# One PSUM tensor over all eight banks; product-key score columns extended into the next bank so the pick is one instruction per head, with the layer-2 result columns moved

A Trainium2 kernel in raw Bass, reviewed for correctness before it was run.

## The reference

~~~python
import numpy as np
import jax
import jax.numpy as jnp
def _softmax(x, axis=-1):
    return jax.nn.softmax(x, axis=axis)
def _gelu(x):
    return jax.nn.gelu(x, approximate=True)
def _silu(x):
    return jax.nn.silu(x)
def _sigmoid(x):
    return jax.nn.sigmoid(x)
def _layernorm(x, axis=-1, eps=1e-05):
    m = jnp.mean(x, axis=axis, keepdims=True)
    v = jnp.var(x, axis=axis, keepdims=True)
    return (x - m) / jnp.sqrt(v + eps)
def _scatter_add(tgt, idx, src, axis=0):
    return tgt.at[idx].add(src)
def _segment_sum(src, seg, n):
    return jax.ops.segment_sum(src, seg, n)
kernel_name = 'mk_xattn_ffn_d2_seqx_r8_f35d84'
def setup_inputs(seed: int=0):
    np.random.seed(seed)
    _w = jnp.asarray
    def _rec_inputs():
        import jax
        import jax.numpy as jnp
        _rk = jax.random.key(seed)
        x = -0.0005207 + 1.001 * jax.random.normal(jax.random.fold_in(_rk, 1), (32, 128, 128), jnp.float32)
        _lenS = 128 - jax.random.randint(jax.random.fold_in(_rk, 7), (32,), 0, max(1, 128 // 4) + 1, jnp.int32)
        _lenS2 = 77 - jax.random.randint(jax.random.fold_in(_rk, 8), (32,), 0, max(1, 77 // 4) + 1, jnp.int32)
        _ctx_1024P = jax.random.normal(jax.random.fold_in(_rk, 11), (32, 16, 128), jnp.float32)
        _ctx_1024c = jax.random.dirichlet(jax.random.fold_in(_rk, 511), 0.3 * jnp.ones((16,), jnp.float32), (32, 77))
        _ctx_1024t = jnp.einsum('bsk,bkd->bsd', _ctx_1024c, _ctx_1024P)
        _ctx_1024t = _ctx_1024t * jax.lax.rsqrt(jnp.mean(jnp.square(_ctx_1024t)) + 1e-12) * 0.953939
        ctx_1024 = 2.81802e-05 + 1.00001 * (_ctx_1024t + 0.3 * jax.random.normal(jax.random.fold_in(_rk, 611), (32, 77, 128), jnp.float32))
        return (x, ctx_1024)
    x, ctx_1024 = _rec_inputs()
    def _L0_xattn_setup():
        import jax, jax.numpy as jnp
        import numpy as np
        E = 128
        H = 16
        D = E // H
        key = jax.random.key(seed)
        ks = jax.random.split(key, 12)
        B, Tq, Tk = (2, 128, 1024)
        s = 0.02
        return {'hidden_states': jax.random.normal(ks[0], (B, Tq, E), jnp.float32), 'key_value_states': jax.random.normal(ks[1], (B, Tk, E), jnp.float32), 'Wq': jax.random.normal(ks[2], (E, E), jnp.float32) * s, 'bq': jnp.zeros((E,), jnp.float32), 'Wk': jax.random.normal(ks[3], (E, E), jnp.float32) * s, 'bk': jnp.zeros((E,), jnp.float32), 'Wv': jax.random.normal(ks[4], (E, E), jnp.float32) * s, 'bv': jnp.zeros((E,), jnp.float32), 'Wo': jax.random.normal(ks[5], (E, E), jnp.float32) * s, 'bo': jnp.zeros((E,), jnp.float32), 'stride': 16}
    _L0_xattn_all = _L0_xattn_setup()
    _L0_xattn_in = {k: v for k, v in _L0_xattn_all.items() if k in ('Wq', 'bq', 'Wk', 'bk', 'Wv', 'bv', 'Wo', 'bo')}
    del _L0_xattn_all
    def _L0_ffn_setup():
        import jax, jax.numpy as jnp
        import numpy as np
        key = jax.random.key(seed)
        k1, k2, k3, k4 = jax.random.split(key, 4)
        B, T, M = (4, 256, 128)
        E, F = (16, 512)
        x = jax.random.normal(k1, (B, T, M), dtype=jnp.float32) * 0.02
        Wg = jax.random.normal(k2, (M, E), dtype=jnp.float32) * 0.02
        w1 = jax.random.normal(k3, (E, M, F), dtype=jnp.float32) * 0.02
        w2 = jax.random.normal(k4, (E, F, M), dtype=jnp.float32) * 0.02
        return {'x': x, 'Wg': Wg, 'w1': w1, 'w2': w2}
    _L0_ffn_all = _L0_ffn_setup()
    _L0_ffn_in = {k: v for k, v in _L0_ffn_all.items() if k in ('Wg', 'w1', 'w2')}
    del _L0_ffn_all
    def _L1_xattn_setup():
        import jax, jax.numpy as jnp
        import numpy as np
        B, T, D = (8, 256, 128)
        key = jax.random.key(seed)
        kq, kk, kv = jax.random.split(key, 3)
        return {'query': jax.random.normal(kq, (B, T, D), dtype=jnp.float32), 'key': jax.random.normal(kk, (B, T, D), dtype=jnp.float32), 'value': jax.random.normal(kv, (B, T, D), dtype=jnp.float32)}
    _L1_xattn_all = _L1_xattn_setup()
    _L1_xattn_in = {k: v for k, v in _L1_xattn_all.items() if k in ()}
    del _L1_xattn_all
    def _L1_ffn_setup():
        import jax, jax.numpy as jnp
        import numpy as np
        B, T, H = (2, 256, 128)
        I = 512
        HEADS = 4
        RET = 128
        NUM_EXPERTS = 512
        NUM_KEYS = 64
        K = 8
        key = jax.random.key(seed)
        ks = jax.random.split(key, 7)
        return {'hidden_states': jax.random.normal(ks[0], (B, T, H), jnp.float32), 'W_up': jax.random.normal(ks[1], (I, H), jnp.float32) * 0.02, 'W_down': jax.random.normal(ks[2], (H, I), jnp.float32) * 0.02, 'W_q': jax.random.normal(ks[3], (HEADS * RET, H), jnp.float32) * 0.02, 'keys': jax.random.normal(ks[4], (HEADS, NUM_KEYS, 2, RET // 2), jnp.float32) * 0.02, 'down_embed': jax.random.normal(ks[5], (NUM_EXPERTS, H), jnp.float32) * 0.02, 'up_embed': jax.random.normal(ks[6], (NUM_EXPERTS, H), jnp.float32) * 0.02}
    _L1_ffn_all = _L1_ffn_setup()
    _L1_ffn_in = {k: v for k, v in _L1_ffn_all.items() if k in ('W_up', 'W_down', 'W_q', 'keys', 'down_embed', 'up_embed')}
    del _L1_ffn_all
    return {'x': x, 'ctx_1024': ctx_1024, 'L0_xattn_Wq': _L0_xattn_in['Wq'], 'L0_xattn_bq': _L0_xattn_in['bq'], 'L0_xattn_Wk': _L0_xattn_in['Wk'], 'L0_xattn_bk': _L0_xattn_in['bk'], 'L0_xattn_Wv': _L0_xattn_in['Wv'], 'L0_xattn_bv': _L0_xattn_in['bv'], 'L0_xattn_Wo': _L0_xattn_in['Wo'], 'L0_xattn_bo': _L0_xattn_in['bo'], 'L0_ffn_Wg': _L0_ffn_in['Wg'], 'L0_ffn_w1': _L0_ffn_in['w1'], 'L0_ffn_w2': _L0_ffn_in['w2'], 'L1_ffn_W_up': _L1_ffn_in['W_up'], 'L1_ffn_W_down': _L1_ffn_in['W_down'], 'L1_ffn_W_q': _L1_ffn_in['W_q'], 'L1_ffn_keys': _L1_ffn_in['keys'], 'L1_ffn_down_embed': _L1_ffn_in['down_embed'], 'L1_ffn_up_embed': _L1_ffn_in['up_embed']}
def reference(x, ctx_1024, L0_xattn_Wq, L0_xattn_bq, L0_xattn_Wk, L0_xattn_bk, L0_xattn_Wv, L0_xattn_bv, L0_xattn_Wo, L0_xattn_bo, L0_ffn_Wg, L0_ffn_w1, L0_ffn_w2, L1_ffn_W_up, L1_ffn_W_down, L1_ffn_W_q, L1_ffn_keys, L1_ffn_down_embed, L1_ffn_up_embed):
    import jax
    import jax.numpy as jnp
    def _L0_xattn_ref(hidden_states, key_value_states, Wq, bq, Wk, bk, Wv, bv, Wo, bo, stride):
        import jax, jax.numpy as jnp
        import numpy as np
        E = 128
        H = 16
        D = E // H
        B, Tq, _ = hidden_states.shape
        Tk = key_value_states.shape[1]
        scaling = D ** (-0.5)
        Q = (hidden_states @ Wq.T + bq).reshape(B, Tq, H, D).transpose(0, 2, 1, 3)
        K = (key_value_states @ Wk.T + bk).reshape(B, Tk, H, D).transpose(0, 2, 1, 3)
        V = (key_value_states @ Wv.T + bv).reshape(B, Tk, H, D).transpose(0, 2, 1, 3)
        m = Tk // stride
        idx = jnp.arange(H)[:, None] + stride * jnp.arange(m)[None, :]
        gather = idx[None, :, :, None]
        Kg = jnp.take_along_axis(K, gather, axis=2)
        Vg = jnp.take_along_axis(V, gather, axis=2)
        scores = jnp.einsum('bhqd,bhkd->bhqk', Q, Kg) * scaling
        attn = jax.nn.softmax(scores, axis=-1)
        out = jnp.einsum('bhqk,bhkd->bhqd', attn, Vg)
        out = out.transpose(0, 2, 1, 3).reshape(B, Tq, E)
        return out @ Wo.T + bo
    def _L0_ffn_ref(x, Wg, w1, w2):
        import jax, jax.numpy as jnp
        import numpy as np
        d = x.shape[-1]
        xr = x.reshape(-1, d)
        S = xr.shape[0]
        E = Wg.shape[1]
        C = (S + E - 1) // E
        gate = jax.nn.softmax(xr @ Wg, axis=-1)
        idx = jnp.argmax(gate, axis=1)
        gates_s = jnp.take_along_axis(gate, idx[:, None], axis=1)[:, 0]
        onehot = jax.nn.one_hot(idx, E, dtype=jnp.int32)
        loc = jnp.sum((jnp.cumsum(onehot, axis=0) - 1) * onehot, axis=1)
        valid = loc < C
        loc_pad = jnp.minimum(loc, C)
        dispatched = jnp.zeros((E, C + 1, d), dtype=x.dtype).at[idx, loc_pad].set(xr)
        dispatched = dispatched[:, :C]
        h = jax.nn.relu(jnp.einsum('ecm,emf->ecf', dispatched, w1))
        expert_out = jnp.einsum('ecf,efm->ecm', h, w2)
        gathered = expert_out[idx, jnp.minimum(loc, C - 1)]
        combined = gathered * (gates_s * valid.astype(x.dtype))[:, None]
        return combined.reshape(x.shape)
    def _L1_xattn_ref(query, key, value):
        import jax, jax.numpy as jnp
        import numpy as np
        B, T, D = (8, 256, 128)
        d = query.shape[-1]
        scores = jnp.einsum('bqd,bkd->bqk', query, key) * d ** (-0.5)
        tril = jnp.tril(jnp.ones((query.shape[1], key.shape[1]), dtype=bool))
        scores = jnp.where(tril, scores, -jnp.inf)
        attn = jax.nn.softmax(scores, axis=-1)
        return jnp.einsum('bqk,bkd->bqd', attn, value)
    def _L1_ffn_ref(hidden_states, W_up, W_down, W_q, keys, down_embed, up_embed):
        import jax, jax.numpy as jnp
        import numpy as np
        B, T, H = (2, 256, 128)
        I = 512
        HEADS = 4
        RET = 128
        NUM_EXPERTS = 512
        NUM_KEYS = 64
        K = 8
        b, t, hd = hidden_states.shape
        h, nk, _, n = keys.shape
        q = jnp.einsum('btd,ed->bte', hidden_states, W_q)
        q = q.reshape(b, t, 2, h, n).transpose(2, 0, 1, 3, 4)
        sim = jnp.einsum('pbthn,hkpn->pbthk', q, keys)
        scores_xy, idx_xy = jax.lax.top_k(sim, K)
        sx, sy = (scores_xy[0], scores_xy[1])
        ix, iy = (idx_xy[0], idx_xy[1])
        all_scores = (sx[..., :, None] + sy[..., None, :]).reshape(b, t, h, K * K)
        all_idx = (ix[..., :, None] * nk + iy[..., None, :]).reshape(b, t, h, K * K)
        scores, pk = jax.lax.top_k(all_scores, K)
        indices = jnp.take_along_axis(all_idx, pk, axis=-1)
        de = down_embed[indices]
        ue = up_embed[indices]
        w = jax.nn.silu(jnp.einsum('btd,bthkd->bthk', hidden_states, de) * jax.nn.softmax(scores, axis=-1))
        experts_states = jnp.einsum('bthk,bthkd->btd', w, ue)
        dense = jnp.einsum('bti,di->btd', jax.nn.silu(jnp.einsum('btd,id->bti', hidden_states, W_up)), W_down)
        return dense + experts_states
    x = x + _L0_xattn_ref(_layernorm(x, axis=-1), ctx_1024, L0_xattn_Wq, L0_xattn_bq, L0_xattn_Wk, L0_xattn_bk, L0_xattn_Wv, L0_xattn_bv, L0_xattn_Wo, L0_xattn_bo, 16)
    x = x + _L0_ffn_ref(_layernorm(x, axis=-1), L0_ffn_Wg, L0_ffn_w1, L0_ffn_w2)
    x = x + _L1_xattn_ref(_layernorm(x, axis=-1), ctx_1024, ctx_1024)
    x = x + _L1_ffn_ref(_layernorm(x, axis=-1), L1_ffn_W_up, L1_ffn_W_down, L1_ffn_W_q, L1_ffn_keys, L1_ffn_down_embed, L1_ffn_up_embed)
    return x
_drawn_inputs = setup_inputs
def setup_inputs(seed=0):
    import zlib
    import numpy as np
    out = dict(_drawn_inputs(seed))
    spreads = {'L0_xattn_bq': (0.0, 0.8),
     'L0_xattn_bk': (0.0, 0.8),
     'L0_xattn_bv': (0.0, 0.401),
     'L0_xattn_bo': (0.0, 0.1)}
    factors = {'L0_xattn_Wq': 8.0,
     'L0_xattn_Wk': 8.0,
     'L0_ffn_Wg': 8.0,
     'L0_ffn_w1': 8.0,
     'L0_ffn_w2': 8.0,
     'L1_ffn_W_q': 8.0,
     'L1_ffn_keys': 8.0,
     'L1_ffn_down_embed': 8.0,
     'L1_ffn_up_embed': 7.226}
    for name, (base, spread) in spreads.items():
        noise = np.random.default_rng([zlib.crc32(name.encode()), seed]).standard_normal(out[name].shape)
        drawn = base * np.exp(spread * noise) if base else spread * noise
        out[name] = jnp.asarray(drawn.astype(out[name].dtype))
    for name, factor in factors.items():
        out[name] = (out[name] * factor).astype(out[name].dtype)
    return out
~~~

## The kernel before

This version passed the check below.

Parts that the change does not touch are left out, as marked.

~~~python
from contextlib import ExitStack
import numpy as np
import concourse.bass as bass
from concourse import mybir
F32 = mybir.dt.float32
BF16 = mybir.dt.bfloat16
U32 = mybir.dt.uint32
ALU = mybir.AluOpType
ACT = mybir.ActivationFunctionType
AXX = mybir.AxisListType.X
P = 128
D = 128
NT = 32
BT = 4
TT = 2 * BT
NB = NT // BT
NI = NB // 2
TK = 77
HEADS_A = 16
DH = D // HEADS_A
KJ = TK // HEADS_A
KA = KJ * HEADS_A
NE = 16
CAP = NT * P // NE
F = 512
FC = F // P
NBUF = 4
HP = 4
NK = 64
TOP = 8
PE_N = 512
XI = PE_N // NK
LATE = 4
SUMS = TOP + (TOP - 1) * LATE
DENSE = XI * NK
WIDE = DENSE + SUMS
ROOM = WIDE + SUMS
HD = 1
LAST_HEADS = (1, 2, 3, 0)
EPS = 1e-5
MASKED = -1e30
DUMP = NT * P
class Steps:
    def __init__(self, eng, sem):
        self.eng, self.sem, self.n = eng, sem, 0
    def turn(self):
        self.eng.sem_clear(self.sem)
        self.n = 0
    def mark(self, ins):
        ins.then_inc(self.sem, 1)
        self.n += 1
        return self.n
    def need(self, n):
        self.eng.wait_ge(self.sem, n)
    def __call__(self, ins):
        self.need(self.mark(ins))
def program(nc, a):
    with ExitStack() as ctx:
        def sb(name, shape, dt=F32):
            return ctx.enter_context(nc.sbuf_tensor(f"{name}_sb", shape, dt))
        def sem(name):
            return ctx.enter_context(nc.semaphore(name))
        bank = [ctx.enter_context(nc.psum_tensor(f"bank{n}", [P, 512], F32)) for n in range(8)]
        two = range(2)
        x_all = sb("x_all", [P, NT, D])
        ctx_nat = sb("ctx_nat", [TK, NT, D])
        ctx_t = sb("ctx_t", [P, NT, TK])
        ident = sb("ident", [P, P])
        head_mask = sb("head_mask", [P, KA])
        before = sb("before", [P, P], BF16)
        ones_bf = sb("ones_bf", [P, P], BF16)
        causal = sb("causal", [P, TK])
        expert_less = sb("expert_less", [P, NE])
        centre = sb("centre", [P, P])
        dump_row = sb("dump_row", [P, NT])
        minus_half = sb("minus_half", [P, TT])
        eps1 = sb("eps1", [P, 1])
        eps_d = sb("eps_d", [P, 1])
        arena = sb("arena", [P, 4, HP * ROOM])
        vv = [arena[:, p, :].rearrange("p (h w) -> p h w", h=HP) for p in two]
        pp = [arena[:, 2 + p, 0:HP * WIDE].rearrange("p (h w) -> p h w", h=HP) for p in two]
        zeros = arena[:, 2, 0:1024]
        he = [arena[:, 0, p * FC * CAP:(p + 1) * FC * CAP].rearrange("p (c s) -> p c s", c=FC) for p in two]
        xe = [arena[:, 1, b * CAP:(b + 1) * CAP].rearrange("p (s d) -> p s d", s=2) for b in range(NBUF)]
        xe_t = [arena[:, 1, (NBUF + p) * CAP:(NBUF + p + 1) * CAP] for p in two]
        ye = [arena[:, 1, (NBUF + 2 + p) * CAP:(NBUF + 3 + p) * CAP].rearrange("p (s d) -> p s d", s=2) for p in two]
        xh_t = [arena[:, 3, p * BT * P:(p + 1) * BT * P].rearrange("p (b t) -> p b t", b=BT) for p in two]
        wq = sb("wq", [P, D])
        wk_t = sb("wk_t", [P, D])
        wv_t = sb("wv_t", [P, D])
# ... lines 91 to 98 left out
        w_up_t = sb("w_up_t", [P, F])
        w_down_t = sb("w_down_t", [P, FC, D])
        down_t = sb("down_t", [P, PE_N])
        up_e = sb("up_e", [P, FC, D])
        wq1 = sb("wq1", [P, HP, D])
        keys1 = sb("keys1", [P, HP, NK])
# ... lines 105 to 135 left out
        w1 = [sb(f"w1_{b}", [P, F]) for b in range(NBUF)]
        w2 = [sb(f"w2_{b}", [P, FC, D]) for b in range(NBUF)]
        made_row = sb("made_row", [P, NT], U32)
        yg = [sb(f"yg{p}", [P, BT, D]) for p in two]
# ... lines 140 to 147 left out
        x3_t = sb("x3_t", [P, NT, P])
        first = [sb(f"first{p}", [P, HP, 3 * TOP]) for p in two]
        sim_y = [sb(f"sim_y{p}", [P, HP - 1, NK]) for p in two]
        picked_all = sb("picked", [P, 2, HP * WIDE])
        picked = [picked_all[:, p, :].rearrange("p (h w) -> p h w", h=HP) for p in two]
        made_x = picked_all[:, :, :].rearrange("p o w -> p (o w)")[:, 0:NT * D].rearrange("p (n d) -> p n d", n=NT)
        xt = [sb(f"xt{p}", [P, P]) for p in two]
        h1 = [sb(f"h1{p}", [P, FC, P]) for p in two]
        near = [sb(f"near{p}", [P, HP, 3 * TOP]) for p in two]
        best = [sb(f"best{p}", [P, HP, TOP]) for p in two]
        bexp = [sb(f"bexp{p}", [P, HP, TOP]) for p in two]
        bsum = [sb(f"bsum{p}", [P, HP]) for p in two]
        w_t = [sb(f"w_t{p}", [P, FC, P]) for p in two]
        wts_kv, wts_a, wts_d, wts_z, ctx_in = map(sem, "wts_kv wts_a wts_d wts_z ctx_in".split())
        held, cleared = sem("held"), sem("cleared")
# ... lines 163 to 167 left out
         sc_mm, shift_ready, exp_ready, attn_ready, at_mm, at_ready, o_mm, x1_ready, xh_ready, xht_mm, xht_ready,
         lg_mm, lshift_ready, lexp_ready, oh_ready, carry_ready, loc_mm, loc_read, loc_ready, rows_ready, wg_mm, wg_ready) = map(sem, (
            "stat1_ready rstd1_ready stat2_ready rstd2_ready xn_ready xnt_mm xnt_ready kv_mm km_ready vm_ready g_mm g_ready u_mm u_ready "
            "sc_mm shift_ready exp_ready attn_ready at_mm at_ready o_mm x1_ready xh_ready xht_mm xht_ready "
            "lg_mm lshift_ready lexp_ready oh_ready carry_ready loc_mm loc_read loc_ready rows_ready wg_mm wg_ready").split())
        scattered = [[sem(f"scattered{n}{p}") for p in two] for n in two]
        w_in = [sem(f"w_in{b}") for b in range(NBUF)]
        xe_in = [sem(f"xe_in{b}") for b in range(NBUF)]
        xet_mm, xet_ready, h_mm, h_lo, h_hi, y_mm, y_ready = map(sem, "xet_mm xet_ready h_mm h_lo h_hi y_mm y_ready".split())
        y_out = [sem(f"y_out{p}") for p in two]
        made_row_ready = sem("made_row_ready")
        gathered = [sem(f"gathered{n}") for n in range(NB)]
        cc_mm, cc_ready = sem("cc_mm"), sem("cc_ready")
        (x2_ready, cstat2_ready, crstd2_ready, cstat3_ready, crstd3_ready, cxnt_mm, cxnt_ready, csc_mm, cmax_ready, cbias_ready, cexp_ready, cpt_mm,
         cpt_ready, co_mm, x3_ready, croot3_ready) = map(sem, (
            "x2_ready cstat2_ready crstd2_ready cstat3_ready crstd3_ready cxnt_mm cxnt_ready csc_mm cmax_ready cbias_ready cexp_ready cpt_mm "
            "cpt_ready co_mm x3_ready croot3_ready").split())
        (down_mm, xt3_mm, xt3_ready, cxh_ready, sim_mm, sim_ready, score_mm, up_mm, h1_ready, near_ready, vv_ready,
         best_ready, own_ready, bexp_ready, norm_ready, pp_ready, picked_ready, weighed, silu_ready, tail_ready, wt_mm,
         out_mm, x4_ready) = map(sem, (
            "down_mm xt3_mm xt3_ready cxh_ready sim_mm sim_ready score_mm up_mm h1_ready near_ready vv_ready "
            "best_ready own_ready bexp_ready norm_ready pp_ready picked_ready weighed silu_ready tail_ready wt_mm "
            "out_mm x4_ready").split())
        xt_in = [sem(f"xt_in{p}") for p in two]
        wt_ready = [sem(f"wt_ready{p}") for p in two]
        def sims(p):
            return bank[4 * p + 1][:, :].rearrange("p (s h k) -> p s h k", s=2, h=HP)
        def top_y(p):
            return sims(p)[:, 0][:, :, 0:TOP]
        def most(p):
            return sims(p)[:, 0][:, :, TOP]
        stored = [sem(f"stored{p}") for p in two]
        ctx_row = ctx_t[:, :, :].rearrange("p n k -> p (n k)")
        pieces = [(lo, min(lo + 512, NT * TK)) for lo in range(0, NT * TK, 512)]
        block = ctx.enter_context(nc.Block())
        FIRST = 0
        def load_expert(eng, e, b):
            eng.dma_start(w1[b][:, :], a["w1"][bass.ds(e, 1), :, :].rearrange("o m f -> m (o f)")).then_inc(w_in[b], 16)
            eng.dma_start(w2[b][:, :, :], a["w2"][bass.ds(e, 1), :, :].rearrange("o (c f) m -> f (o c) m", c=FC)
                          ).then_inc(w_in[b], 16)
        x_rows = a["x"].rearrange("b t d -> t b d")
        out_rows = a["out"].rearrange("b t d -> t b d")
        def begin(eng, sems, by=1):
            for s in sems:
                eng.sem_inc(s, by)
        def hold(eng, s, value):
            eng.wait_ge(s, value)
            eng.sem_inc(held, 1)
        @block.sync
        def _(sp):
            begin(sp, (*x_in, *xe_in, *y_out, *xt_in), 16)
            def load_blocks(i):
                for p in two:
                    sp.wait_ge(x_in[p], 16 + 32 * i)
                    sp.dma_start(x_all[:, bass.ds(i * TT + p * BT, BT), :],
# ... lines 223 to 229 left out
            for b in range(NBUF):
                load_expert(sp, b, b)
            sp.dma_start(ctx_nat[:, :, :], a["ctx"].rearrange("b k d -> k b d")).then_inc(ctx_in, 16)
            for t, src in ((w_up_t[:, :], a["w_up_t"]), (w_down_t[:, :, :], a["w_down_t"].rearrange("(c i) d -> i c d", c=FC)),
                           (down_t[:, :], a["down_t"]), (up_e[:, :, :], a["up_e"].rearrange("(c i) d -> i c d", c=FC))):
                sp.dma_start(t, src).then_inc(wts_d, 16)
            with sp.Fori(2, NI) as i:
# ... lines 237 to 240 left out
            def load_slots(i, b):
                sp.wait_ge(xe_in[b], 16 + 16 * i)
                sp.dma_start(xe[b][:, :, :],
                             a["slots"][bass.ds(i * NBUF * CAP + b * CAP, CAP), :].rearrange("(s p) d -> p s d", p=P)
                             ).then_inc(xe_in[b], 16)
            def experts(i, more):
                for b in range(NBUF):
                    if more:
                        sp.wait_ge(xet_mm, 1 + NBUF * i + b + 1)
                        load_slots(i + 1, b)
                    sp.wait_ge(y_ready, 1 + NBUF * i + b + 1)
                    sp.dma_start(a["made"][bass.ds(i * NBUF * CAP + b * CAP, CAP), :].rearrange("(s p) d -> p s d", p=P),
                                 ye[b % 2][:, :, :]).then_inc(y_out[b % 2], 16)
                    if more:
                        load_expert(sp, i * NBUF + NBUF + b, b)
            for b in range(NBUF):
                load_slots(0, b)
            with sp.Fori(0, NE // NBUF - 1) as i:
                experts(i, True)
            experts(NE // NBUF - 1, False)
            def load_d(i):
                for p in two:
                    sp.wait_ge(up_mm, 1 + 2 * i)
                    sp.wait_ge(xt_in[p], 16 + 16 * i)
                    sp.dma_start(xt[p][:, :], x3_t[:, bass.ds(i * 2 + p, 1), :].rearrange("d o t -> d (o t)")
                                 ).then_inc(xt_in[p], 16)
            def store_d(i):
                for p in two:
                    sp.wait_ge(x4_ready, 1 + 2 * i + p + 1)
                    sp.dma_start(out_rows[:, bass.ds(i * 2 + p, 1), :],
                                 x_all[:, bass.ds(i * 2 + p, 1), :]).then_inc(stored[p], 16)
# ... lines 272 to 283 left out
        def _(pool):
# ... lines 285 to 310 left out
            def roots1(i):
# ... lines 312 to 316 left out
                step(pool.tensor_tensor(nb[:, :], mv[:, :, 0], rstd[:, :], ALU.mult))
                pool.tensor_scalar(nb[:, :], nb[:, :], -1.0, None, ALU.mult).then_inc(rstd1_ready, 1)
            def roots2(i):
                pool.wait_ge(stat2_ready, 2 * i + 2)
# ... lines 321 to 324 left out
                step(pool.tensor_tensor(nb2[:, :], mv2[:, :, 0], rstd2[:, :], ALU.mult))
                pool.tensor_scalar(nb2[:, :], nb2[:, :], -1.0, None, ALU.mult).then_inc(rstd2_ready, 1)
            def counts(i):
                pool.wait_ge(oh_ready, i + 1)
# ... lines 329 to 331 left out
                pool.wait_ge(loc_mm, i + 1)
                pool.tensor_tensor(carry[:, :], carry[:, :], oh_sums[:, 0, :], ALU.add).then_inc(carry_ready, 1)
            def rows(i):
                tiles = slice(i * TT, i * TT + TT)
# ... lines 336 to 376 left out
            def biases3(g):
# ... lines 378 to 381 left out
                step(pool.tensor_tensor(cnb[p][:, :], cmv3[p][:, :, 0], crstd[p][:, :], ALU.mult))
                pool.tensor_scalar(cnb[p][:, :], cnb[p][:, :], -1.0, None, ALU.mult).then_inc(crstd3_ready, 1)
            for p in two:
                pool.wait_ge(y_out[p], 16 + 16 * (NE // 2))
# ... lines 386 to 394 left out
            def sums(i, p):
                pool.wait_ge(near_ready, 2 * i + p + 1)
                pool.tensor_tensor(vv[p][:, 0:HP - 1, 0:DENSE].rearrange("p h (i j) -> p h i j", i=XI),
                                   near[p][:, 0:HP - 1, TOP:2 * TOP].unsqueeze(3).broadcast_to([P, HP - 1, XI, NK]),
                                   sim_y[p][:, :, :].unsqueeze(2).broadcast_to([P, HP - 1, XI, NK]),
                                   ALU.add).then_inc(vv_ready, 1)
            def weigh(i, p):
                pool.wait_ge(pp_ready, 2 * i + p + 1)
                pool.wait_ge(picked_ready, 1 + 2 * i + p + 1)
                pool.tensor_tensor(pp[p][:, :, :], pp[p][:, :, :], picked[p][:, :, :], ALU.mult).then_inc(weighed, 1)
            with pool.Fori(0, NT // 2 - 1) as i:
                sums(i, 0)
# ... lines 407 to 412 left out
            pool.wait_ge(pp_ready, NT)
            pool.wait_ge(picked_ready, 1 + NT)
            for h in LAST_HEADS:
                pool.tensor_tensor(pp[1][:, h, :], pp[1][:, h, :], picked[1][:, h, :], ALU.mult).then_inc(weighed, 1)
        @block.scalar
        def _(act):
# ... lines 419 to 467 left out
            def choice_exps(i):
                act.wait_ge(lshift_ready, i + 1)
                act.activation(lexp[:, :, :], lexp[:, :, :], ACT.Exp).then_inc(lexp_ready, 1)
            def turn(i, j, more):
                exps(i, 0)
                if j is not None:
# ... lines 474 to 596 left out
            def best_exps(i):
                for p in two:
                    act.wait_ge(best_ready, 1 + 2 * i + p + 1)
                    act.activation(bexp[p][:, :, :], best[p][:, :, :], ACT.Exp).then_inc(bexp_ready, 1)
            def exps(i, p):
                act.wait_ge(best_ready, 1 + 2 * i + p + 1)
# ... lines 603 to 605 left out
                act.wait_ge(own_ready, 2 * i + p + 1)
                act.activation(pp[p][:, :, :], vv[p][:, :, 0:WIDE], ACT.Exp).then_inc(pp_ready, 1)
            def silus(i, p):
                act.wait_ge(norm_ready, 2 * i + p + 1)
# ... lines 610 to 613 left out
            def weights_out(i, p):
                act.wait_ge(wt_mm, 2 * i + p + 1)
                copy(wt_ready[p], w_t[p][:, :, :], bank[4 * p][:, :].rearrange("p (c t) -> p c t", c=FC))
            def turn(i, j, more):
                if j is not None:
                    silus(j, 1)
# ... lines 620 to 651 left out
        def _(pe):
# ... lines 653 to 674 left out
            def tokens_t(i, p):
# ... lines 676 to 680 left out
                ins.then_inc(xnt_mm, 1)
            def scores(i, p):
                pe.wait_ge(xnt_ready, 2 * i + p + 1)
                pe.wait_ge(g_ready, 2 * i + p + 1)
# ... lines 685 to 720 left out
            def places(i):
# ... lines 722 to 730 left out
                pe.matmul(o.rearrange("p (b e) -> p b e", b=TT), ones_bf[:, :],
                          carry[:, :].unsqueeze(1).broadcast_to([P, TT, NE]), start=False, stop=True).then_inc(loc_mm, 1)
            pe.wait_ge(wts_kv, 64)
            keys_values(0, 0)
# ... lines 735 to 741 left out
            tokens_t(0, 1)
            def turn(i, j, more):
                scores(i, 0)
                if j is not None:
# ... lines 746 to 823 left out
            def tokens_t(g):
# ... lines 825 to 829 left out
                ins.then_inc(cxnt_mm, 1)
            def scores(g):
                p = g % 2
                pe.wait_ge(cxnt_ready, g + 1)
# ... lines 834 to 863 left out
            tokens_t(0)
            scores(0)
            tokens_t(1)
            probabilities_t(0)
            scores(1)
            for g in range(NB - 1):
                attention(g)
                if g:
                    last_tokens_t(g - 1)
                if g + 2 < NB:
                    tokens_t(g + 2)
                probabilities_t(g + 1)
                if g + 2 < NB:
                    scores(g + 2)
            attention(NB - 1)
            last_tokens_t(NB - 2)
            pe.wait_ge(wts_d, 64)
            def keys(i):
                for p in two:
                    pe.wait_ge(xt_in[p], 32 + 16 * i)
                    pe.wait_ge(best_ready, 1 + 2 * i - 2 + p + 1 if i is not FIRST else 1)
                    pe.matmul(bank[4 * p + 1][:, :], xt[p][:, :], z1[:, :], start=True, stop=True).then_inc(sim_mm, 1)
            def up(i, p):
                pe.wait_ge(h1_ready, 1 + 2 * i - 2 + p + 1 if i is not FIRST else 1)
                for c in range(FC):
                    ins = pe.matmul(bank[4 * p][:, c * P:(c + 1) * P], w_up_t[:, c * P:(c + 1) * P], xt[p][:, :],
                                    start=True, stop=True)
                ins.then_inc(up_mm, 1)
            def scores(i, p):
                pe.wait_ge(picked_ready, 1 + 2 * i - 2 + p + 1 if i is not FIRST else 1)
                pe.matmul(bank[4 * p + 2][:, :], xt[p][:, :], down_t[:, :], start=True, stop=True).then_inc(score_mm, 1)
            def down(i, p):
                pe.wait_ge(h1_ready, 1 + 2 * i + p + 1)
                pe.wait_ge(x4_ready, 1 + 2 * i - 2 + p + 1 if i is not FIRST else 1)
                for c in range(FC):
                    pe.matmul(bank[4 * p + 3][:, 0:D], h1[p][:, c, :], w_down_t[:, c, :], start=c == 0, stop=False)
            def back(j, p, more=True):
                pe.wait_ge(tail_ready, 2 * j + p + 1)
                if more:
                    pe.wait_ge(h1_ready, 1 + 2 * j + 2 + p + 1)
                for c in range(FC):
                    for h in range(HP):
                        n = P - 1 if c == FC - 1 and h > 0 else P
                        ins = pe.matmul(bank[4 * p][0:n, c * P:(c + 1) * P], pp[p][:, h, c * P:c * P + n], ident[:, :],
                                        is_transpose=True, start=h == 0, stop=h == HP - 1)
                ins.then_inc(wt_mm, 1)
            def add_experts(j, p):
                pe.wait_ge(wt_ready[p], 1 + j + 1)
                for c in range(FC):
                    ins = pe.matmul(bank[4 * p + 3][:, 0:D], w_t[p][:, c, :], up_e[:, c, :], start=False, stop=c == FC - 1)
                ins.then_inc(out_mm, 1)
            def turn(i, j, more):
                if j is not None:
                    back(j, 0)
                    back(j, 1)
                if more:
                    keys(i + 1)
                if j is not None:
                    add_experts(j, 0)
                    add_experts(j, 1)
                for p in two:
                    down(i, p)
                    if more:
                        scores(i + 1, p)
                        up(i + 1, p)
            pe.wait_ge(cmax_ready, NB)
            keys(FIRST)
            for p in two:
                scores(FIRST, p)
            for p in two:
                up(FIRST, p)
            last_tokens_t(NB - 1)
            pe.wait_ge(xt3_ready, NB)
            turn(FIRST, None, True)
            with pe.Fori(1, NT // 2 - 1) as i:
                turn(i, i - 1, True)
            turn(NT // 2 - 1, NT // 2 - 2, False)
            back(NT // 2 - 1, 0, more=False)
            pe.wait_ge(cleared, 1)
            for n, h in enumerate(LAST_HEADS):
                pe.wait_ge(silu_ready, NT + n)
                for c in range(FC):
                    if h == 0 and c == FC - 1:
                        pe.wait_ge(tail_ready, NT)
                    rows = P - 1 if c == FC - 1 and h > 0 else P
                    ins = pe.matmul(bank[4][0:rows, c * P:(c + 1) * P], pp[1][:, h, c * P:c * P + rows], ident[:, :],
                                    is_transpose=True, start=False, stop=n == HP - 1, skip_group_check=True)
            ins.then_inc(wt_mm, 1)
            for p in two:
                add_experts(NT // 2 - 1, p)
        @block.vector
        def _(dve):
            begin(dve, (y_ready, x4_ready, best_ready, picked_ready))
            step = Steps(dve, dve_steps)
            def own_tile(i, p, t):
                return x_all[:, i * TT + p * BT + t, :]
            def own_statistics(i, p, bn, mv, done):
                for t in range(BT):
                    ins = dve.bn_stats(bn[:, p * BT + t, :], own_tile(i, p, t))
                step(ins)
                for t in range(BT):
                    ins = dve.bn_aggr(mv[:, p * BT + t, :], bn[:, p * BT + t, :])
                ins.then_inc(done, 1)
            def statistics1(i, p):
                if i:
                    dve.wait_ge(rstd1_ready, i)
                hold(dve, x_in[p], 16 + 32 * i + 32)
                own_statistics(i, p, bn, mv, stat1_ready)
            def keys_values(i, p):
                dve.wait_ge(kv_mm, 2 * i + p + 1)
                if i:
                    dve.wait_ge(sc_mm, 2 * (i - 1) + p + 1)
                    dve.wait_ge(u_mm, 2 * (i - 1) + p + 1)
                kv = bank[p][:, :].rearrange("p (v b k) -> p v b k", v=2, b=BT)
                for v, (dst, bias, done) in enumerate(((km, bk, km_ready), (vm, bv, vm_ready))):
                    dve.scalar_tensor_tensor(out=dst[p][:, :, :], in0=kv[:, v], scalar=bias[:, 0:1],
                                             in1=head_mask[:, :].unsqueeze(1).broadcast_to([P, BT, KA]),
                                             op0=ALU.add, op1=ALU.mult).then_inc(done, 1)
            def values(i, p):
                dve.wait_ge(u_mm, 2 * i + p + 1)
                if i:
                    dve.wait_ge(o_mm, 2 * (i - 1) + p + 1)
                dve.scalar_tensor_tensor(out=uv[p][:, :, :], in0=bo_rows[:, :].unsqueeze(1).broadcast_to([KA, BT, D]),
                                         scalar=1.0 / HEADS_A,
                                         in1=bank[p][0:KA, :].rearrange("p (b d) -> p b d", b=BT),
                                         op0=ALU.mult, op1=ALU.add).then_inc(u_ready, 1)
            def shift(i, p):
                dve.wait_ge(sc_mm, 2 * i + p + 1)
# ... lines 992 to 996 left out
                dve.tensor_tensor(attn[p][:, :, :].rearrange("p b (j h) -> p b j h", j=KJ), s,
                                  m.unsqueeze(2).broadcast_to([P, BT, KJ, HEADS_A]), ALU.subtract).then_inc(shift_ready, 1)
            def divide(i, p):
                dve.wait_ge(exp_ready, 2 * i + p + 1)
                s = attn[p][:, :, :].rearrange("p b (j h) -> p b j h", j=KJ)
                m = ssum[p][:, :].rearrange("p (b h) -> p b h", b=BT)
                step(dve.tensor_reduce(m, s.rearrange("p b j h -> p b h j"), AXX, ALU.add))
                step(dve.reciprocal(ssum[p][:, :], ssum[p][:, :]))
                dve.tensor_tensor(s, s, m.unsqueeze(2).broadcast_to([P, BT, KJ, HEADS_A]), ALU.mult).then_inc(attn_ready, 1)
            def add_attention(i, p):
                blk = x_all[:, i * TT + p * BT:i * TT + p * BT + BT, :]
                dve.wait_ge(o_mm, 2 * i + p + 1)
                dve.tensor_tensor(blk, blk, bank[4 + p][:, :].rearrange("p (b d) -> p b d", b=BT), ALU.add).then_inc(x1_ready, 1)
            def statistics2(i, p):
                if i:
# ... lines 1012 to 1014 left out
            def choices(i):
                lg = bank[7][:, 0:TT * NE].rearrange("p (b e) -> p b e", b=TT)
                numbers = expert_less[:, :].unsqueeze(1).broadcast_to([P, TT, NE])
                dve.wait_ge(lg_mm, 2 * i + 2)
                if i:
# ... lines 1020 to 1028 left out
            def choice_shift(i):
# ... lines 1030 to 1032 left out
                dve.tensor_tensor(lexp[:, :, :], logit[:, :, :], rstd2[:, :].unsqueeze(2).broadcast_to([P, TT, NE]),
                                  ALU.mult).then_inc(lshift_ready, 1)
            def locations(i):
                dve.wait_ge(loc_mm, i + 1)
# ... lines 1037 to 1039 left out
                dve.tensor_tensor(place[:, :, :], onehot[:, :, :],
                                  bank[7][:, 256:256 + TT * NE].rearrange("p (b e) -> p b e", b=TT),
                                  ALU.mult).then_inc(loc_read, 1)
                dve.wait_ge(loc_read, i + 1)
                dve.tensor_reduce(loc[:, :], place[:, :, :], AXX, ALU.add).then_inc(loc_ready, 1)
            def gates(i):
                dve.wait_ge(lexp_ready, i + 1)
# ... lines 1047 to 1049 left out
                step(dve.tensor_tensor(gate[:, i * TT:i * TT + TT], lsum[:, :], valid[:, :], ALU.mult))
            def turn(i, j, more):
                shift(i, 0)
                if j is not None:
# ... lines 1054 to 1080 left out
            dve.wait_ge(wts_a, 16 * 5)
            dve.tensor_copy(bq_rows[:, :], bq[:, :].broadcast_to([P, P])).then_inc(wg_ready, 1)
            keys_values(0, 0)
            keys_values(0, 1)
# ... lines 1085 to 1150 left out
            def biases(g):
                p = g % 2
                dve.wait_ge(crstd2_ready, g + 1)
                dve.wait_ge(cmax_ready, g + 1)
                dve.tensor_tensor(cbias[p][:, :], cmax[p][:, :], cscale[p][:, :], ALU.mult).then_inc(cbias_ready, 1)
            def shares(g):
                p = g % 2
                dve.wait_ge(cexp_ready, g + 1)
                step(dve.reciprocal(csum[p][:, :], csum[p][:, :]))
            def add_attention(g):
                p = g % 2
                dve.wait_ge(co_mm, g + 1)
                for t in range(BT):
                    n = g * BT + t
                    ins = dve.scalar_tensor_tensor(out=tile(n), in0=bank[4 * p + 3][:, t * D:(t + 1) * D],
                                                   scalar=csum[p][:, t:t + 1], in1=tile(n), op0=ALU.mult, op1=ALU.add)
                ins.then_inc(x3_ready, 1)
            step.turn()
# ... lines 1169 to 1190 left out
            def near_tops(i, p):
                hold(dve, sim_ready, 2 * i + p + 1)
                for h in range(HP):
                    ins = dve.max(first[p][:, h, 0:TOP], sims(p)[:, 0, h, 0:NK - XI])
                step(ins)
                for h in range(HP):
                    ins = dve.max(top_y(p)[:, h, :], sims(p)[:, 1, h, :])
                for h in range(HP):
                    ins = dve.max(first[p][:, h, 2 * TOP:3 * TOP], first[p][:, h, 0:2 * TOP])
                step(ins)
                step(dve.tensor_tensor(most(p), first[p][:, :, 2 * TOP], top_y(p)[:, :, 0], ALU.add))
                dve.tensor_tensor(near[p][:, :, :], first[p][:, :, :], most(p).unsqueeze(2).broadcast_to([P, HP, 3 * TOP]),
                                  ALU.subtract).then_inc(near_ready, 1)
            def own_sums(i, p):
                dve.wait_ge(near_ready, 2 * i + p + 1)
                dve.tensor_tensor(vv[p][:, HP - 1, 0:DENSE].rearrange("p (i j) -> p i j", i=XI),
                                  near[p][:, HP - 1, TOP:2 * TOP].unsqueeze(2).broadcast_to([P, XI, NK]),
                                  sims(p)[:, 1, HP - 1, :].unsqueeze(1).broadcast_to([P, XI, NK]),
                                  ALU.add).then_inc(own_ready, 1)
            def best_pairs(i, p):
                dve.wait_ge(near_ready, 2 * i + p + 1)
                top = top_y(p)
                dst = vv[p][:, :, DENSE:ROOM].rearrange("p h (s w) -> p h s w", s=2)
                firsts = near[p][:, :, :].rearrange("p h (s k) -> p h s k", s=3)[:, :, 0:3:2]
                dve.tensor_tensor(dst[:, :, :, 0:TOP], firsts[:, :, :, 0:1].broadcast_to([P, HP, 2, TOP]),
                                  top.unsqueeze(2).broadcast_to([P, HP, 2, TOP]), ALU.add)
                for s in two:
                    ins = dve.tensor_tensor(dst[:, :, s, TOP:SUMS].rearrange("p h (r c) -> p h r c", c=LATE),
                                            firsts[:, :, s, 1:TOP].unsqueeze(3).broadcast_to([P, HP, TOP - 1, LATE]),
                                            top[:, :, 0:LATE].unsqueeze(2).broadcast_to([P, HP, TOP - 1, LATE]), ALU.add)
                step(ins)
                for h in range(HP):
                    ins = dve.max(best[p][:, h, :], vv[p][:, h, WIDE:ROOM])
                ins.then_inc(best_ready, 1)
            def pick(i, p):
                got = bank[4 * p + 2]
                dve.wait_ge(best_ready, 1 + 2 * i + p + 1)
                dve.wait_ge(vv_ready, 2 * i + p + 1)
                dve.wait_ge(own_ready, 2 * i + p + 1)
                dve.wait_ge(score_mm, 2 * i + p + 1)
                for lo, hi, scores in ((DENSE, WIDE, got[:, PE_N - 1:PE_N].broadcast_to([P, SUMS])), (0, DENSE, got[:, :])):
                    for h in range(HP):
                        ins = dve.scalar_tensor_tensor(out=picked[p][:, h, lo:hi], in0=vv[p][:, h, lo:hi],
                                                       scalar=best[p][:, h, TOP - 1:TOP], in1=scores,
                                                       op0=ALU.is_ge, op1=ALU.mult)
                ins.then_inc(picked_ready, 1)
            def norms(i, p):
                dve.wait_ge(bexp_ready, 2 * i + p + 1)
                step(dve.tensor_reduce(bsum[p][:, :], bexp[p][:, :, :], AXX, ALU.add))
                dve.reciprocal(bsum[p][:, :], bsum[p][:, :]).then_inc(norm_ready, 1)
            def tail(j, p, last=None):
                dve.wait_ge(silu_ready, 2 * j + p + 1 if last is None else NT + HP - 1)
                dve.tensor_reduce(pp[p][:, 0, PE_N - 1:PE_N], pp[p][:, :, PE_N - 1:WIDE], mybir.AxisListType.XY, ALU.add
                                  ).then_inc(tail_ready, 1)
            def result(j, p):
                dve.wait_ge(out_mm, 2 * j + p + 1)
                xs = x_all[:, bass.ds(2 * j + p, 1), :].rearrange("p o d -> p (o d)")
                dve.tensor_tensor(xs, xs, bank[4 * p + 3][:, 0:D], ALU.add).then_inc(x4_ready, 1)
            def turn(i, j, more):
                step.turn()
                best_pairs(i, 1)
                if j is not None:
                    tail(j, 1)
                pick(i, 0)
                norms(i, 0)
                pick(i, 1)
                if j is not None:
                    result(j, 0)
                norms(i, 1)
                if j is not None:
                    result(j, 1)
                if more:
                    near_tops(i + 1, 0)
                    own_sums(i + 1, 0)
                    best_pairs(i + 1, 0)
                tail(i, 0)
                if more:
                    near_tops(i + 1, 1)
                    own_sums(i + 1, 1)
            step.turn()
            near_tops(0, 0)
            own_sums(0, 0)
            best_pairs(0, 0)
            near_tops(0, 1)
            own_sums(0, 1)
            turn(0, None, True)
            with dve.Fori(1, NT // 2 - 1) as i:
                turn(i, i - 1, True)
            turn(NT // 2 - 1, NT // 2 - 2, False)
            dve.wait_ge(h1_ready, 1 + NT)
            dve.memset(bank[4][:, :], 0.0).then_inc(cleared, 1)
# ... lines 1282 to 1284 left out
def kernel(**inputs):
# ... lines 1286 to 1290 left out
    arrays = {
        "x": i["x"], "ctx": i["ctx_1024"], "ctx_t": i["ctx_1024"].transpose(2, 0, 1),
        "wq": i["L0_xattn_Wq"], "wk_t": i["L0_xattn_Wk"].T, "wv_t": i["L0_xattn_Wv"].T, "wo_t": i["L0_xattn_Wo"].T,
        "bq": i["L0_xattn_bq"], "bk": i["L0_xattn_bk"], "bv": i["L0_xattn_bv"], "bo": i["L0_xattn_bo"],
        "wg": i["L0_ffn_Wg"], "w1": i["L0_ffn_w1"], "w2": i["L0_ffn_w2"],
        "w_up_t": i["L1_ffn_W_up"].T, "w_down_t": i["L1_ffn_W_down"].T, "w_q": i["L1_ffn_W_q"], "keys": keys,
        "down_t": i["L1_ffn_down_embed"].T, "up_e": i["L1_ffn_up_embed"],
    }
    arrays = {name: np.ascontiguousarray(value) for name, value in arrays.items()}
    nc = bacc.Bacc("TRN2", target_bir_lowering=False, num_devices=1)
    args = {name: nc.dram_tensor(name, value.shape, F32, kind="ExternalInput").ap() for name, value in arrays.items()}
    args["out"] = nc.dram_tensor("out", (NT, P, D), F32, kind="ExternalOutput").ap()
    args["slots"] = nc.dram_tensor("slots", (DUMP + NT * P, D), F32, kind="Internal").ap()
    args["made"] = nc.dram_tensor("made", (NE * CAP, D), F32, kind="Internal").ap()
    program(nc, args)
    return run_bass_kernel_spmd(nc, [arrays], core_ids=[0]).results[0]["out"]
~~~

## The change

The pick stage used two vector instructions per head: one for the 512 dense scores and one for the 36 extra sums, which all use the last expert's score. The change allocates PSUM as one tensor. The tensor engine writes 36 copies of that last score at the start of the next bank, so one 548-column read covers both. The FFN result moves to columns 128 to 255 of that bank, and `add_experts` gains a wait on the pick. This halves the vector instructions of `pick`.

~~~diff
--- before.py
+++ after.py
@@ -59,9 +59,10 @@
         def sb(name, shape, dt=F32):
             return ctx.enter_context(nc.sbuf_tensor(f"{name}_sb", shape, dt))
         def sem(name):
             return ctx.enter_context(nc.semaphore(name))
-        bank = [ctx.enter_context(nc.psum_tensor(f"bank{n}", [P, 512], F32)) for n in range(8)]
+        banks = ctx.enter_context(nc.psum_tensor("banks", [P, 8 * 512], F32))
+        bank = [banks[:, n * 512:(n + 1) * 512] for n in range(8)]
         two = range(2)
         x_all = sb("x_all", [P, NT, D])
         ctx_nat = sb("ctx_nat", [TK, NT, D])
         ctx_t = sb("ctx_t", [P, NT, TK])
@@ -191,8 +192,12 @@
         xt_in = [sem(f"xt_in{p}") for p in two]
         wt_ready = [sem(f"wt_ready{p}") for p in two]
         def sims(p):
             return bank[4 * p + 1][:, :].rearrange("p (s h k) -> p s h k", s=2, h=HP)
+        def scores_of(p):
+            return banks[:, (4 * p + 2) * 512:(4 * p + 2) * 512 + WIDE]
+        def results(p):
+            return bank[4 * p + 3][:, P:P + D]
         def top_y(p):
             return sims(p)[:, 0][:, :, 0:TOP]
         def most(p):
             return sims(p)[:, 0][:, :, TOP]
@@ -890,14 +895,16 @@
                                     start=True, stop=True)
                 ins.then_inc(up_mm, 1)
             def scores(i, p):
                 pe.wait_ge(picked_ready, 1 + 2 * i - 2 + p + 1 if i is not FIRST else 1)
-                pe.matmul(bank[4 * p + 2][:, :], xt[p][:, :], down_t[:, :], start=True, stop=True).then_inc(score_mm, 1)
+                pe.matmul(bank[4 * p + 2][:, :], xt[p][:, :], down_t[:, :], start=True, stop=True)
+                pe.matmul(bank[4 * p + 3][:, 0:SUMS], xt[p][:, :], down_t[:, PE_N - 1:PE_N].broadcast_to([P, SUMS]),
+                          start=True, stop=True).then_inc(score_mm, 1)
             def down(i, p):
                 pe.wait_ge(h1_ready, 1 + 2 * i + p + 1)
                 pe.wait_ge(x4_ready, 1 + 2 * i - 2 + p + 1 if i is not FIRST else 1)
                 for c in range(FC):
-                    pe.matmul(bank[4 * p + 3][:, 0:D], h1[p][:, c, :], w_down_t[:, c, :], start=c == 0, stop=False)
+                    pe.matmul(results(p), h1[p][:, c, :], w_down_t[:, c, :], start=c == 0, stop=False)
             def back(j, p, more=True):
                 pe.wait_ge(tail_ready, 2 * j + p + 1)
                 if more:
                     pe.wait_ge(h1_ready, 1 + 2 * j + 2 + p + 1)
@@ -906,12 +913,14 @@
                         n = P - 1 if c == FC - 1 and h > 0 else P
                         ins = pe.matmul(bank[4 * p][0:n, c * P:(c + 1) * P], pp[p][:, h, c * P:c * P + n], ident[:, :],
                                         is_transpose=True, start=h == 0, stop=h == HP - 1)
                 ins.then_inc(wt_mm, 1)
-            def add_experts(j, p):
+            def add_experts(j, p, more=True):
                 pe.wait_ge(wt_ready[p], 1 + j + 1)
+                if more:
+                    pe.wait_ge(picked_ready, 1 + 2 * j + 2 + p + 1)
                 for c in range(FC):
-                    ins = pe.matmul(bank[4 * p + 3][:, 0:D], w_t[p][:, c, :], up_e[:, c, :], start=False, stop=c == FC - 1)
+                    ins = pe.matmul(results(p), w_t[p][:, c, :], up_e[:, c, :], start=False, stop=c == FC - 1)
                 ins.then_inc(out_mm, 1)
             def turn(i, j, more):
                 if j is not None:
                     back(j, 0)
@@ -949,9 +958,9 @@
                     ins = pe.matmul(bank[4][0:rows, c * P:(c + 1) * P], pp[1][:, h, c * P:c * P + rows], ident[:, :],
                                     is_transpose=True, start=False, stop=n == HP - 1, skip_group_check=True)
             ins.then_inc(wt_mm, 1)
             for p in two:
-                add_experts(NT // 2 - 1, p)
+                add_experts(NT // 2 - 1, p, more=False)
         @block.vector
         def _(dve):
             begin(dve, (y_ready, x4_ready, best_ready, picked_ready))
             step = Steps(dve, dve_steps)
@@ -1222,18 +1231,16 @@
                 for h in range(HP):
                     ins = dve.max(best[p][:, h, :], vv[p][:, h, WIDE:ROOM])
                 ins.then_inc(best_ready, 1)
             def pick(i, p):
-                got = bank[4 * p + 2]
                 dve.wait_ge(best_ready, 1 + 2 * i + p + 1)
                 dve.wait_ge(vv_ready, 2 * i + p + 1)
                 dve.wait_ge(own_ready, 2 * i + p + 1)
                 dve.wait_ge(score_mm, 2 * i + p + 1)
-                for lo, hi, scores in ((DENSE, WIDE, got[:, PE_N - 1:PE_N].broadcast_to([P, SUMS])), (0, DENSE, got[:, :])):
-                    for h in range(HP):
-                        ins = dve.scalar_tensor_tensor(out=picked[p][:, h, lo:hi], in0=vv[p][:, h, lo:hi],
-                                                       scalar=best[p][:, h, TOP - 1:TOP], in1=scores,
-                                                       op0=ALU.is_ge, op1=ALU.mult)
+                for h in range(HP):
+                    ins = dve.scalar_tensor_tensor(out=picked[p][:, h, :], in0=vv[p][:, h, 0:WIDE],
+                                                   scalar=best[p][:, h, TOP - 1:TOP], in1=scores_of(p),
+                                                   op0=ALU.is_ge, op1=ALU.mult)
                 ins.then_inc(picked_ready, 1)
             def norms(i, p):
                 dve.wait_ge(bexp_ready, 2 * i + p + 1)
                 step(dve.tensor_reduce(bsum[p][:, :], bexp[p][:, :, :], AXX, ALU.add))
@@ -1244,9 +1251,9 @@
                                   ).then_inc(tail_ready, 1)
             def result(j, p):
                 dve.wait_ge(out_mm, 2 * j + p + 1)
                 xs = x_all[:, bass.ds(2 * j + p, 1), :].rearrange("p o d -> p (o d)")
-                dve.tensor_tensor(xs, xs, bank[4 * p + 3][:, 0:D], ALU.add).then_inc(x4_ready, 1)
+                dve.tensor_tensor(xs, xs, results(p), ALU.add).then_inc(x4_ready, 1)
             def turn(i, j, more):
                 step.turn()
                 best_pairs(i, 1)
                 if j is not None:
~~~

## The check

The check is the build for the chip, then a run in the instruction-level simulator with its race detector on. The run must end, and the outputs must be finite and agree with the reference within bounds. The ways it can end:

A. it passes
B. a data race: two accesses to the same memory (SBUF, PSUM or DRAM) that nothing orders, a PSUM bank conflict among them
C. a semaphore race: a wait that different increments can meet, or an increment or clear that is not ordered with a wait and can change what the wait sees
D. deadlock or hang: instructions wait on each other for ever, whether the build finds the cycle, the simulator stops, or the run times out
E. NaN or inf turns up in an output or on the way
F. wrong values: finite, but they differ from the reference by more than the check allows
G. a read of memory that was never written or still holds another tile's data, or an access out of bounds
H. the build refuses the kernel: no space, an operand or instruction that the hardware rules do not allow, or a check of the builder such as low-precision accumulation
I. the chip stops the program with an error

## The review, before the run

**Shapes.** `SUMS` is 8 + 7·4 = 36 and `WIDE` is 548. `scores_of(p)` covers all of bank 4p+2 and columns 0–35 of bank 4p+3. `picked[p][:, h, :]` and `vv[p][:, h, 0:WIDE]` are also 548 wide. Each matmul stays inside one bank. `pick` has one PSUM tensor input, and the Trainium skill ("Advanced Engine Details and Errata") allows one instruction to read several banks. `results(p)` at columns 128–255 is disjoint from 0–35. Slicing `bank[n]` as a view is the same kind of use as the `arena` views.

**Steady state, pick against add_experts.** `picked_ready` starts at 1. For j=0, p=0 the new wait is 1+0+2+0+1 = 4, which is `pick(1, 0)`, the right one. In the vector engine's `turn`, `pick(i, 0)` and `pick(i, 1)` both precede `result(j, 0)`, so no cycle shows. The tail passes `more=False`, and the last `turn` waits on pick(15, p), which exists.

**Steady state, result against next scores.** `down(i, p)` waits for `x4_ready` of trip i-1, and `scores(i+1, p)` follows it on the tensor engine. That is ordered.

**Entry from the attention phase.** This place deserves the least trust. Bank 4p+3 belongs to the earlier phase: `add_attention(g)` reads `bank[4 * p + 3][:, t * D:(t + 1) * D]`. With NB = 8, group 7 has p = 1 and uses bank 7.

The tensor engine runs `attention(NB - 1)`, `last_tokens_t(NB - 2)`, `keys(FIRST)`, then `scores(FIRST, p)`. Only afterwards come `last_tokens_t(NB - 1)` and `pe.wait_ge(xt3_ready, NB)`.

`scores(FIRST, 1)` now writes bank 7 columns 0–35. Its own wait is `picked_ready` ≥ 1, met by `begin`. `cmax_ready` ≥ 8 concerns the attention maxima, and `xt_in` ≥ 32 concerns tiles 0 and 1 of group 0. None of these follows `add_attention(7)`, which reads the same bytes. Previously the first writer of bank 4p+3 was `down(FIRST, p)`, behind the `xt3_ready` wait.

`load_d`'s prologue is not shown. It cannot wait for `xt3_ready` = 8, because that would need a later tensor-engine instruction.

**last_tokens_t(NB-1).** Its body is not shown. Banks 0–2 and 4–6 already hold the first trip's sims, scores and up products, so it must use bank 3 or 7. It would then overwrite the fresh columns 0–35 before `pick(0, ·)` reads them. The copy out of bank 3 for group 6 also has no visible order before `scores(FIRST, 0)`.

**First trip, pick against down.** `turn(FIRST, None, True)` has no `add_experts`, so the new `picked_ready` wait is absent. `down(0, p)` waits only on `h1_ready` and `x4_ready` ≥ 1, and writes bank 4p+3 while `pick(0, p)` may be reading it. The columns differ but the bank and quadrants are the same. The Trainium skill ("PSUM — Partial Sum Buffer") calls that a collision.

**Accumulation bits.** `down(i, p)` opens the result group with `start=c == 0` and leaves it open with `stop=False`. `scores(i+1, p)` then issues `start=True` in the same bank, and `add_experts(i, p)` continues in the next turn with `start=False`. By the same PSUM page, a starting matmul clears the written bits of the whole 2 KiB bank on the quadrants it writes. The first `add_experts` matmul therefore overwrites the dense sum.

Disjoint columns do not help. Trips 0–14 lose `W_down · silu(W_up x)`, roughly 0.05 per element. Only trip 15, with no following `scores`, keeps it. A group checker, hinted at by `skip_group_check=True` elsewhere, could object instead.

**What is met first.** The unordered write into bank 7 comes at the start of the last phase, before the first `add_experts`. If the race detector lets it through, wrong values follow. No uninitialised read was found: `score_mm` now follows both matmuls, in issue order.

Chances: A 2%, B 54%, C 1%, D 2%, E 1%, F 25%, G 3%, H 8%, I 4%.

Forecast: B

## The result

The version failed with a data race.

~~~text
PsumBankConflict: PSUM bank conflict (core 0): PE WRITE(banks) and the earlier DVE READ(banks) both use PSUM bank 7, partitions 0-31, and nothing orders them: the earlier instruction is DVE instruction #500 and engine PE is only synchronized with DVE instructions through #495. Two engines may not access one 2048-byte PSUM bank within the same 32-partition quadrant at the same time, reads included and whether or not their bytes overlap (here partitions 0-127 on DVE and 0-127 on PE): the bank is one single-ported RAM per partition and the hardware does not arbitrate. On trn2 the NEFF runs to completion and NRT reports TRAINIUM_NC_ERROR_TYPE_PSUM_COLLISION (NRT_EXEC_COMPLETED_WITH_ERR, code 1004), a colliding read can return corrupted data and a colliding Activation or DVE write is mostly dropped; measured for every pairing of a PE write, an Activation read or write and a DVE read or write in one block, clean across quadrants and across banks. Order the two with a semaphore wait, or put them on different banks. (neuron-cc's scheduler fences such pairs, in a pass concourse does not run; Tile serializes the accesses to each PSUM bank.)
Prior Instruction I-3537 : DVE TensorScalarPtr out=[dt.float32@x_all_sb_set+3968:[[4096, 128], [1, 128]]] in=[dt.float32@banks_set+3968:[[4096, 128], [1, 128]], dt.float32@csum1_sb_set+3:[[4, 128], [1, 1]], dt.float32@x_all_sb_set+3968:[[4096, 128], [1, 128]]] op0=AluOpType.mult reverse0=False op1=AluOpType.add reverse1=False apply_transpose=False is_tensor_scalar_addr=False is_scalar_tensor_tensor=True is_tensor_tensor_scan=False negate_second_output=False  update:S[x3_ready]++1
Current Instruction I-2386 :  PE Matmult out=[dt.float32@banks_set+3584:[[4096, 128], [1, 36]]] in=[dt.float32@down_t_sb_set+511:[[512, 128], [0, 36]], dt.float32@xt1_sb_set:[[128, 128], [1, 128]]] start_tensor_calc=True stop_tensor_calc=True tile_size=(128, 128) tile_position=(0, 0)  update:S[score_mm]++1
~~~

## The repair

A later version passed the same check. Against the failing version:

~~~diff
--- before.py
+++ after.py
@@ -891,23 +891,27 @@
             def up(i, p):
                 pe.wait_ge(h1_ready, 1 + 2 * i - 2 + p + 1 if i is not FIRST else 1)
                 for c in range(FC):
                     ins = pe.matmul(bank[4 * p][:, c * P:(c + 1) * P], w_up_t[:, c * P:(c + 1) * P], xt[p][:, :],
                                     start=True, stop=True)
                 ins.then_inc(up_mm, 1)
             def scores(i, p):
                 pe.wait_ge(picked_ready, 1 + 2 * i - 2 + p + 1 if i is not FIRST else 1)
                 pe.matmul(bank[4 * p + 2][:, :], xt[p][:, :], down_t[:, :], start=True, stop=True)
+            def last_scores(p, first=False):
                 pe.matmul(bank[4 * p + 3][:, 0:SUMS], xt[p][:, :], down_t[:, PE_N - 1:PE_N].broadcast_to([P, SUMS]),
-                          start=True, stop=True).then_inc(score_mm, 1)
+                          start=first, stop=True, skip_group_check=True).then_inc(score_mm, 1)
             def down(i, p):
                 pe.wait_ge(h1_ready, 1 + 2 * i + p + 1)
-                pe.wait_ge(x4_ready, 1 + 2 * i - 2 + p + 1 if i is not FIRST else 1)
+                if i is not FIRST:
+                    pe.wait_ge(x4_ready, 1 + 2 * i - 2 + p + 1)
+                else:
+                    pe.wait_ge(picked_ready, 1 + p + 1)
                 for c in range(FC):
                     pe.matmul(results(p), h1[p][:, c, :], w_down_t[:, c, :], start=c == 0, stop=False)
             def back(j, p, more=True):
                 pe.wait_ge(tail_ready, 2 * j + p + 1)
                 if more:
                     pe.wait_ge(h1_ready, 1 + 2 * j + 2 + p + 1)
                 for c in range(FC):
                     for h in range(HP):
                         n = P - 1 if c == FC - 1 and h > 0 else P
@@ -928,27 +932,29 @@
                 if more:
                     keys(i + 1)
                 if j is not None:
                     add_experts(j, 0)
                     add_experts(j, 1)
                 for p in two:
                     down(i, p)
                     if more:
                         scores(i + 1, p)
+                        last_scores(p)
                         up(i + 1, p)
             pe.wait_ge(cmax_ready, NB)
             keys(FIRST)
             for p in two:
                 scores(FIRST, p)
-            for p in two:
-                up(FIRST, p)
             last_tokens_t(NB - 1)
             pe.wait_ge(xt3_ready, NB)
+            for p in two:
+                last_scores(p, first=True)
+                up(FIRST, p)
             turn(FIRST, None, True)
             with pe.Fori(1, NT // 2 - 1) as i:
                 turn(i, i - 1, True)
             turn(NT // 2 - 1, NT // 2 - 2, False)
             back(NT // 2 - 1, 0, more=False)
             pe.wait_ge(cleared, 1)
             for n, h in enumerate(LAST_HEADS):
                 pe.wait_ge(silu_ready, NT + n)
                 for c in range(FC):
~~~

## Which parts matter

Each of these was run through the same check:

- only the part of the repair at lines 900 to 904 (from `pe.matmul(bank[4 * p + 3][:, 0:SUMS], xt[p][:, :], down_t[:, PE_N - 1:`) of the failing version: deadlocked ("DeadlockException: Deadlock detected! / simulate(): machine quiescent with 47 timeline(s) still parked — deadlock: /   core 0 I-1429: parked on SemWait { wait: SyncWait { sync_type: semaphore, id: 214, ant_name: Some("norm_ready"), wait_mode: sem_ge_imm, wait_value: Some(1), wait_reg: None }, receive_overhead_ns: 4 }")
- the repair without its part at lines 937 to 937 (from `up(i + 1, p)`) of the failing version: deadlocked ("DeadlockException: Deadlock detected! / simulate(): machine quiescent with 28 timeline(s) still parked — deadlock: /   core 0 I-1505: parked on SemWait { wait: SyncWait { sync_type: semaphore, id: 214, ant_name: Some("norm_ready"), wait_mode: sem_ge_reg, wait_value: None, wait_reg: Some("Activation_tmp_1463") }, receive_overhead_ns: 4 }")
- the repair without its part at lines 942 to 946 (from `for p in two:`) of the failing version: deadlocked ("DeadlockException: Deadlock detected! / simulate(): machine quiescent with 47 timeline(s) still parked — deadlock: /   core 0 I-1429: parked on SemWait { wait: SyncWait { sync_type: semaphore, id: 214, ant_name: Some("norm_ready"), wait_mode: sem_ge_imm, wait_value: Some(1), wait_reg: None }, receive_overhead_ns: 4 }")

## Why

The change gave bank 4p+3 a new first writer in the last phase, and in bank 7 nothing orders that writer after a reader of the earlier phase.

The reader is the vector engine's `add_attention(g)`, which takes `in0=bank[4 * p + 3][:, t * D:(t + 1) * D]`. The prior instruction reads `banks_set+3968`. That is 7·512 + 3·128, bank 7 with t = 3. Its output `x_all_sb_set+3968` is 31·128, tile 31. So it is g = 7, p = 1, t = 3, the instruction that carries `.then_inc(x3_ready, 1)`.

The writer has output `banks_set+3584` (bank 7, column 0), 36 columns, operand `xt1_sb_set` and `update:S[score_mm]++1`. That is the new matmul of `scores(·, 1)`. Later trips come after `pe.wait_ge(xt3_ready, NB)`, so this one is `scores(FIRST, 1)`.

After `attention(NB - 1)` the tensor engine runs `last_tokens_t(NB - 2)`, waits for `wts_d` and `cmax_ready`, then runs `keys(FIRST)` and `scores(FIRST, p)`. The wait inside `scores` is `picked_ready` ≥ 1, which `begin` already meets. None of these waits covers `add_attention(7)`, so the message finds PE synchronized only through #495 while the read is #500. Before the change, `scores` touched only bank 4p+2, and `down` touched bank 4p+3 after the `xt3_ready` wait.

The bytes named do not overlap, but the t = 0 read of the same group covers columns 0–127. If the four instructions are numbered in a row it is #497, also unordered, and it does overlap columns 0–35.

**What repairs it.** The 36-column matmul becomes `last_scores`, and its first call moves below `last_tokens_t(NB - 1)` and `pe.wait_ge(xt3_ready, NB)`. That is a real ordering and does not merely silence the check.

The three part runs show that the split and its two calls need each other:

- With only the part at lines 900 to 904, nothing calls `last_scores`. `pick(0, 0)` precedes `norms(0, 0)` on the vector engine and waits for `score_mm` ≥ 1, which never comes. The scalar engine's wait for `norm_ready` ≥ 1 is parked behind it.
- Without the call in `turn`, the two first calls bring `score_mm` to 2. `pick(1, 0)` needs 3, and `norms(1, 0)` stands after it.
- Without the first calls, `last_scores(0)` stands after `down(0, 0)` on the tensor engine. `down(0, 0)` now needs `picked_ready` ≥ 2, which comes from `pick(0, 0)`. `pick(0, 0)` needs `score_mm` ≥ 1 from `last_scores(0)`. This is a true cycle.

**A second fault, never reached.** In the failing version the new matmul has `start=True` and falls between `down(i, p)` and `add_experts(i, p)` in one bank. By the Trainium skill's "PSUM — Partial Sum Buffer", it clears the bank's written bits, so `add_experts` would overwrite the dense sum (not run).

The repair's `start=first` removes this. `down` clears the bits at its own start, so the later matmul overwrites columns 0–35 and leaves the bits of columns 128–255 set. No run isolates this flag, or whether `skip_group_check=True` is needed.

**Other repair lines.** `up` stays after `last_scores`. `load_d` waits on `up_mm` before it reloads `xt[p]`, so this order protects the tile that `last_scores` reads. The wait in `down` on `picked_ready` orders the first pick directly. Whether `h1_ready` already ordered it is not settled, because its increment is not shown.

The merged `pick`, the single `banks` tensor, `results` and the `add_experts` wait stay unchanged in the passing version.

## On a chip

Yes, when the two accesses overlap in time. The same PSUM page measured a tensor-engine write against a vector read in one bank and quadrant: error 1004, and mostly wrong data for the reader. By the code, an early write could also replace columns 0–35 before the t = 0 read; how the two would fall in time on a chip is not shown.

## The review in hindsight

The review was right, in cause and in letter. The deciding step was to go through the waits shown ahead of `scores(FIRST, 1)` and compare it with the old first writer: "Previously the first writer of bank 4p+3 was `down(FIRST, p)`, behind the `xt3_ready` wait." It named bank 7, group 7 and the missing order, which is what the message and its offsets show.

It also found the accumulation-bit fault, which the repair changes as well, and correctly placed it behind the race. Its figure "roughly 0.05 per element" is not derived.

One side claim was left unsettled: that `down(0, p)` "writes bank 4p+3 while `pick(0, p)` may be reading it". It stopped at `h1_ready` without asking what precedes that semaphore. `norms` follows `pick` in the vector engine's `turn`, and `silus` waits for `norm_ready`. That may be a chain to `h1_ready`, whose increment is not shown. The repair adds a direct wait, so the doubt was worth raising, but it was open rather than shown.

## What to carry to other kernels

When a write is added to a PSUM bank, find the bank's last reader in the previous phase and the first wait that covers it. That a prologue hoisted above that wait was safe says nothing about banks it did not touch before. Between two engines, order PSUM by bank and quadrant, because disjoint columns of one bank and quadrant still collide. Look also for a starting matmul placed between the opening and the continuation of another group in the same bank and quadrant: it clears that group's written bits. When an increment moves to a new helper, recount every wait on it, since three partial repairs here deadlocked on the missing or late increment.
